# A change to a kernel

A Trainium2 kernel in Tile. Each change is traced through the code before it is run; then its result is given, and at the end why.

## The inputs

From the reference program:

~~~python
kernel_name = 'mk_seq_preln_d2_jaxref_r8_b7c2e4'
~~~

The reference program's inputs, by name, type and shape:

~~~text
L0_attn_x: float32 [8, 1024, 128]
L0_attn_Wq: float32 [256, 128]
L0_attn_Wkv_down: float32 [64, 128]
L0_attn_Wk_up: float32 [256, 64]
L0_attn_Wv_up: float32 [256, 64]
L0_attn_Wo: float32 [128, 256]
L0_ffn_gate_w: float32 [14, 128]
L0_ffn_w1: float32 [14, 128, 256]
L0_ffn_b1: float32 [14, 256]
L0_ffn_w2: float32 [14, 256, 128]
L0_ffn_b2: float32 [14, 128]
L1_attn_Wq: float32 [128, 128]
L1_attn_Wk: float32 [128, 128]
L1_attn_Wv: float32 [128, 128]
L1_attn_Wo: float32 [128, 128]
L1_ffn_router_w: float32 [8, 128]
L1_ffn_W1: float32 [8, 128, 512]
L1_ffn_b1: float32 [8, 512]
L1_ffn_W2: float32 [8, 512, 128]
L1_ffn_b2: float32 [8, 128]
~~~

## The kernel

This version passes the check below. Parts that the changes do not touch are left out, as marked.

~~~python
from contextlib import ExitStack
from types import SimpleNamespace
import concourse.bass as bass
import concourse.tile as tile
from concourse import mybir
from concourse._compat import with_exitstack
F32 = mybir.dt.float32
BF16 = mybir.dt.bfloat16
U32 = mybir.dt.uint32
AF = mybir.ActivationFunctionType
ALU = mybir.AluOpType
AX = mybir.AxisListType
PSUM = bass.MemoryType.PSUM
P = 128
NB = 8
T = 1024
D = 128
CPB = T // P
NCHUNK = NB * CPB
# ... lines 20 to 23 left out
E0, F0 = 14, 256
K0 = F0 // P
CAP0 = NB * T
TW0 = 256
TI0 = TW0 // P
NT0 = 2 * NB * T // TW0 + E0 - 1
SOONER = 6
NT0_SOON = (2 * SOONER * T - E0 * (TW0 - 1)) // TW0
# ... lines 32 to 34 left out
ROWS0 = E0 * REG0 + TW0
B_W1, B_W2, B_B1, B_B2 = 0, F0, F0 + K0 * D, F0 + K0 * D + K0
B_END = B_B2 + D
# ... lines 38 to 49 left out
BLK = 512
CPK = BLK // P
NBLK = NB * T // BLK
NT1 = NB * T // TW0 + E1 - 1
# ... lines 54 to 64 left out
C_TW = C_E0 + E0
# ... lines 66 to 69 left out
def tile_two_layers(
    ctx: ExitStack,
    tc: tile.TileContext,
    x, wq, wkd, wku, wvu, wo0, gate, blob0,
    wq1, wkv1, wo1, router, blob1, consts, out,
):
    nc = tc.nc
    keep = ctx.enter_context(tc.tile_pool(name="keep", bufs=1))
    stat = ctx.enter_context(tc.tile_pool(name="stat", bufs=2))
    xs = []
    for b in range(NB):
        xb = keep.tile([P, CPB, D], F32, name=f"x{b}", tag=f"x{b}")
        xs.append(xb)
# ... lines 83 to 93 left out
    ones = keep.tile([P, P], F32, name="ones")
    nc.gpsimd.memset(ones, 1.0)
    mhalf = keep.tile([P, CPB], F32, name="mhalf")
    nc.gpsimd.memset(mhalf, -0.5)
    ones_b = ones.bitcast(BF16)
# ... lines 99 to 113 left out
    xT = [None] * NB
    mvs = [keep.tile([P, CPB, 2], F32, name=f"mv{b}", tag=f"mv{b}") for b in range(NB)]
    rstds = [keep.tile([P, CPB], F32, name=f"rs{b}", tag=f"rs{b}") for b in range(NB)]
    def filled(tab, name, rest, ne, grid=None):
        per = CAP0 // TW0
# ... lines 119 to 127 left out
        nc.vector.tensor_tensor_scan(upto, ones[:, :ne], tiles, 0.0, ALU.mult, ALU.add)
# ... lines 129 to 160 left out
        before, soon.base, soon.taken = (tab.tile([P, ne], F32, name=f"{name}0") for name in ("before", "base", "taken"))
# ... lines 162 to 170 left out
    class Shelf:
        def __init__(self, board=None):
            self.board, self.at = board, 0
        def tile(self, shape, dtype, name=None, **kw):
            n = 1
            for size in shape[1:]:
                n *= size
            part = self.board[:shape[0], self.at:self.at + n]
            self.at += n
            if dtype != F32:
                part = part.bitcast(dtype)
            if len(shape) == 3:
                part = part.rearrange("p (a b) -> p a b", a=shape[1])
            return part
    def looked_up(table, nt, engine, top):
        held = {}
        def value(j):
# ... lines 188 to 194 left out
            return held.pop(j)
        return value
    def behind(ins, name, kind=mybir.DependencyClass.NoSync):
        tc.add_manual_dep(
            ins, name, mybir.DependencyInfo(kind, mybir.DependencyReason.DATA), reason="the order of issue"
        )
    layer0 = ctx.enter_context(ExitStack())
    routes = layer0.enter_context(tc.tile_pool(name="routes", bufs=1))
    dram = ctx.enter_context(tc.tile_pool(name="dram", bufs=1, space=bass.MemoryType.DRAM))
    rows_in = dram.tile([ROWS0, D], F32, name="rows_in")
    rows_out = dram.tile([NT0 * TW0, D], F32, name="rows_out")
    shares = routes.tile([P, 2, NB, CPB], F32, name="shares")
    counts = routes.tile([P, E0], F32, name="counts")
# ... lines 208 to 213 stand in the diff
    ranks = tab0.tile([P, 2, NB, CPB], F32, name="ranks")
    def tiles0(blob, tables, work, bank, first, last):
        engines = mybir.EngineType.SP, mybir.EngineType.DVE
        tops = E0 * REG0, E0 - 1
        looks = {}
        def look(j, i):
            soon = j < NT0_SOON
            if (soon, i) not in looks:
                looks[soon, i] = looked_up(
                    (tables.soon if soon else tables.rest)[i], NT0_SOON if soon else last - NT0_SOON,
                    engines[i], tops[i],
                )
            return looks[soon, i](j if soon else j - NT0_SOON)
        def fetch(j):
            r = look(j, 0)
            t = work.tile([P, TI0, D], F32, name="xr", bufs=6)
# ... lines 230 to 235 stand in the diff
            return t
        def stage(j):
            e = look(j, 1)
            t = work.tile([P, 1, B_END], F32, name="wt", bufs=4)
            vec.tensor_copy(t, blob[:, bass.ds(e, 1), :])
            return t[:, 0, :]
        def turn(t):
# ... lines 243 to 248 left out
        def hidden0(w, xt):
            g = work.tile([P, K0, TW0], F32, name="g", bufs=3)
            for k in range(K0):
# ... lines 252 to 255 left out
                nc.scalar.activation(g[:, k, :], ps, AF.Gelu, bias=w[:, B_B1 + k:B_B1 + k + 1])
# ... lines 257 to 273 left out
        made, ahead = [], [fetch(j) for j in range(first, min(first + 4, last))]
        weights = [stage(j) for j in range(first, first + 2)]
        t = ahead.pop(0)
        ready = [(t, turn(t))]
        yield
        for j in range(first, last):
            if j + 4 < last:
                ahead.append(fetch(j + 4))
            if j + 2 < last:
                weights.append(stage(j + 2))
            if ahead:
                t = ahead.pop(0)
                ready.append((t, turn(t)))
            (t, xt), w = ready.pop(0), weights.pop(0)
            made.append((j, t, w, hidden0(w, xt)))
            if len(made) > 1:
                output0(*made.pop(0))
            if j + 1 == last:
                output0(*made.pop(0))
            yield
    with ExitStack() as ph:
# ... lines 295 to 304 stand in the diff
        hand = ctx.enter_context(ExitStack())
        hand.enter_context(tc.manual_schedule(
            engines={mybir.EngineType.PE, mybir.EngineType.DVE, mybir.EngineType.Activation}
        ))
        def pinned(f, *args, **kw):
            return tc.keep_in_program_order(f(*args, **kw))
        wkd_sb = wts.tile([R0, D], F32, name="wkd_sb")
        nc.scalar.dma_start(out=wkd_sb, in_=wkd)
# ... lines 313 to 320 left out
        gate_sb = wts.tile([P, E0], F32, name="gate_sb")
# ... lines 322 to 329 left out
        def load_rest():
            for b in range(2, NB):
                pinned(nc.sync.dma_start, out=xs[b], in_=x[b].rearrange("(c p) d -> p c d", p=P))
            nil = work.tile([P, TI0 * D], F32, name="nil", tag="nums", bufs=2)
            pinned(nc.gpsimd.memset, nil, 0.0)
            pinned(
                nc.gpsimd.dma_start,
                out=rows_in[:E0 * REG0, :].rearrange("(e r) d -> e r d", e=E0)[:, :TW0, :].rearrange(
                    "e (p i) d -> p e (i d)", i=TI0
                ),
                in_=nil.unsqueeze(1).to_broadcast([P, E0, TI0 * D]),
            )
            pinned(
                nc.gpsimd.dma_start,
                out=rows_in[E0 * REG0:, :].rearrange("(p i) d -> p (i d)", i=TI0), in_=nil,
            )
            main = NT0_SOON + NT0_MAIN
            pinned(
# ... lines 348 to 351 left out
        vs, outs = {}, {}
        qTs, kTs, nmps, nbs = {}, {}, {}, {}
        def bank(shape=(P, BLK), name="big"):
            return big.tile(list(shape), F32, name=name, tag="big")
        class Norm:
            def __init__(self, b, c0, n, xn, xt):
                self.b, self.c0, self.n, self.xn, self.xt = b, c0, n, xn, xt
                self.off = stat0.tile([P, n], F32, name=f"off{n}", bufs=3)
                self.st = stat0.tile([P, n, 6], F32, name=f"bnst{n}", bufs=2)
# ... lines 361 to 365 left out
            def power(self):
                cs = slice(self.c0, self.c0 + self.n)
                ve = stat0.tile([P, self.n], F32, name=f"ve{self.n}")
                vec.tensor_scalar(ve, mvs[self.b][:, cs, 1], LN_EPS, None, ALU.add)
                def root():
                    pinned(nc.gpsimd.tensor_tensor, rstds[self.b][:, cs], ve, mhalf[:, :self.n], ALU.pow)
# ... lines 372 to 377 left out
            def scaled(self, i, shared=False):
                for j in (i, i + 1):
                    c = self.c0 + j
                    if shared and j % 2:
                        vec.tensor_scalar(
                            self.xn[:, c, :], xs[self.b][:, c, :], mvs[self.b][:, c, 0:1],
# ... lines 384 to 386 left out
                    nc.scalar.activation(
                        self.xn[:, c, :], xs[self.b][:, c, :], AF.Identity, bias=self.off[:, j:j + 1],
                        scale=rstds[self.b][:, c:c + 1],
                    )
            def turned(self, i, n=CPK):
                tp = bank((P, n, P), "tp")
                for j in range(n):
                    nc.tensor.transpose(tp[:, j, :], self.xn[:, self.c0 + i + j, :], ident)
                c = self.c0 + i
                nc.scalar.copy(self.xt[:, c * P:(c + n) * P], tp.rearrange("p c t -> p (c t)"))
        def combined_weights():
            ps = bank((P, 2, 8 * HD0), "lat")
            for i, w in enumerate((wku_sb, wvu_sb)):
                nc.tensor.matmul(ps[:, i, :], lhsT=wkd_sb, rhs=w, start=True, stop=True)
            return [lambda w=w, i=i: nc.scalar.copy(w, ps[:, i, :]) for i, w in enumerate((wk_sb, wv_sb))]
# ... lines 402 to 411 left out
        def project(n, of_k, h):
# ... lines 413 to 417 left out
            cols = slice(h * BLK, (h + 1) * BLK)
# ... lines 419 to 421 left out
        def largest(n, qc, kb, heads):
            if n not in nmps:
                nmps[n] = stat0.tile([P, 4, CPB, 2], F32, name="nmp")
                nbs[n] = work.tile([P, T], BF16, name="nb")
            for h in heads:
                r = slice(32 * h, 32 * h + 32)
                ps = bank()
                nc.tensor.matmul(
                    ps, lhsT=qTs[n][r, qc * P:(qc + 1) * P], rhs=kTs[n][r, kb * BLK:(kb + 1) * BLK],
# ... lines 431 to 434 left out
        def spread(n, qb):
            nm = stat0.tile([P, 4, CPK], F32, name="nm")
            spreading.append((n, qb, nm))
            vec.tensor_reduce(nm, nmps[n][:, :, qb * CPK:(qb + 1) * CPK, :], AX.X, ALU.min)
        def split():
            n, qb, nm = spreading[0]
            whole = nm.rearrange("p h c -> p c h")
            rest = stat0.tile([P, CPK, 4], F32, name="rest_m", bufs=1)
# ... lines 443 to 446 left out
        def spread_rows():
            n, qb, nm = spreading.pop(0)
# ... lines 449 to 453 left out
            nc.scalar.copy(nbs[n][:, qb * BLK:(qb + 1) * BLK], ps.rearrange("p c t -> p (c t)"))
        def scores(n, qb, kc, e, heads):
            cols = slice(qb * BLK, (qb + 1) * BLK)
            for h in heads:
                r = slice(32 * h, 32 * h + 32)
                r3 = slice(32 * h, 32 * h + 3)
                st = bank(name="st")
                nc.tensor.matmul(st, lhsT=ones_h[r3, :], rhs=nbs[n][r3, cols], start=True, stop=False)
                nc.tensor.matmul(
                    st, lhsT=kTs[n][r, kc * P:(kc + 1) * P], rhs=qTs[n][r, cols], start=False, stop=True
                )
                nc.scalar.activation(e[:, h, :], st, AF.Exp, scale=SCALE0)
        nums, dens, tops = {}, {}, []
        def weigh(n, qb, kc, e, half=None):
            b, g = divmod(n, 2)
            if kc == 0 and half != 1:
                nums[n, qb] = pvd.tile([P, BLK], F32, name="num")
            cols = slice(0, BLK) if half is None else slice(half * BLK // 2, (half + 1) * BLK // 2)
            for h in range(4):
                c0 = (4 * g + h) * HD0
                nc.tensor.matmul(
                    nums[n, qb][32 * h:32 * h + 32, cols], lhsT=vs[b][:, kc, c0:c0 + HD0], rhs=e[:, h, cols],
                    start=kc == 0 and half != 1, stop=kc == CPB - 1 and half != 0,
                )
        def add_up(n, qb, e, first, last):
            if first:
                dens[n, qb] = bank(name="den")
            for h in range(4):
                nc.tensor.matmul(
                    dens[n, qb][32 * h:32 * h + 32, :], lhsT=ones[:, :HD0], rhs=e[:, h, :], start=first, stop=last
                )
        def settle(n, qb, late=False):
            b, g = divmod(n, 2)
            if (b, 0) not in outs:
                outs[b, 0] = work.tile([P, 2, T], F32, name="outT", bufs=1)
            out_b, top, den = outs[b, 0], tops.pop(0), dens.pop((n, qb))
            few = stat0.tile([P, BLK // 32], F32, name="few")
            def invert():
                turned = work.tile([P, BLK // 32, 32], F32, name="dens", bufs=1)
                vec.transpose(turned.rearrange("p c d -> p (c d)"), den)
                vec.reciprocal(few, turned[:, :, 0])
            def divide():
                s = work.tile([P, BLK // 32, 32], F32, name="dens", bufs=1)
                vec.transpose(s, few.unsqueeze(2).to_broadcast([P, BLK // 32, 32]))
                def multiply():
                    args = out_b[:, g, qb * BLK:(qb + 1) * BLK], top, s.rearrange("p c d -> p (c d)"), ALU.mult
                    if late:
                        vec.tensor_tensor(*args)
                    else:
                        pinned(nc.gpsimd.tensor_tensor, *args)
                return multiply
            return invert, divide
        def numerator(n, qb):
            s = work.tile([P, BLK], F32, name="nums", bufs=2)
            nc.scalar.copy(s, nums.pop((n, qb)))
            tops.append(s)
        moving = []
        restart = wts.tile([P, E0, CPB + 1], F32, name="restart")
        nc.gpsimd.memset(restart, 1.0)
        nc.gpsimd.memset(restart[:, :, 0], 0.0)
        class Finish:
            def __init__(self, b, c0, n):
                self.b, self.c0, self.n = b, c0, n
                self.shape = [P, n, E0]
                self.flat = "p c e -> p (c e)"
                self.copy = nc.scalar.copy if n == CPB else vec.tensor_copy
                self.stat = stat0
                self.kept = {} if not c0 else {
                    name: routes.tile([P, CPK, *rest], F32, name=f"{name}_late")
                    for name, rest in (("pr", (E0,)), ("top2", ()))
                }
            def project(self, i, n=CPK):
                b, c0 = self.b, self.c0 + i
                ps = bank((P, n, D), "op")
                for j in range(n):
                    c = c0 + j
                    for g in range(2):
                        nc.tensor.matmul(
                            ps[:, j, :], lhsT=outs[b, 0][:, g, c * P:(c + 1) * P], rhs=wo0_sb[:, g, :],
                            start=g == 0, stop=g == 1,
                        )
                xv = xs[b][:, c0:c0 + n, :]
                return lambda: vec.tensor_tensor(xv, ps, xv, ALU.add)
# ... lines 537 to 543 stand in the diff
            def tile(self, name, shape=None, **kw):
                if self.stat is not stat0:
                    return self.stat.tile(shape or self.shape, F32, name=f"{name}_late", bufs=1)
                return stat0.tile([P, CPB, *(shape or self.shape)[2:]], F32, name=name, **kw)[:, :self.n]
            def logits(self):
                lg = bank(self.shape, "lg")
                for j in range(self.n):
                    c = self.c0 + j
# ... lines 552 to 564 left out
            def exponentials(self):
                self.ex = self.tile("ex")
                nc.scalar.activation(self.ex, self.pr, AF.Exp)
            def indices(self):
                return cst[:, C_I14:C_I14 + E0].unsqueeze(1).to_broadcast(self.shape)
# ... lines 570 to 575 left out
            def first(self):
# ... lines 577 to 596 left out
            def exponential2(self):
                self.e2 = self.tile("e2", [P, self.n])
                nc.scalar.activation(self.e2, self.top2, AF.Exp)
# ... lines 600 to 604 left out
            def weights(self):
# ... lines 606 to 609 left out
                for k, p in enumerate((self.p1, self.p2)):
                    vec.tensor_tensor(shares[:, k, self.b, self.c0:self.c0 + self.n], p, s, ALU.mult)
            both = None
            def start_count(self):
                self.both = stat0.tile([P, E0, CPB + 1], F32, name="both", bufs=1)
# ... lines 615 to 617 left out
            def count(self):
                n = self.n
                ahead = stat0.tile([P, E0, CPB + 1], F32, name="ahead", bufs=1)
# ... lines 621 to 634 left out
            def rank(self):
                ps = bank([P, E0, self.n], "rk")
# ... lines 637 to 639 left out
                nc.tensor.matmul(
                    ps.rearrange("p e c -> p (e c)"), lhsT=ones, rhs=self.ahead, start=False, stop=True
                )
                def pick():
                    self.picks = []
                    for oh in (self.oh1, self.oh2):
                        pick = self.tile("cand")
                        vec.tensor_tensor(pick, ps.rearrange("p e c -> p c e"), oh, ALU.mult)
                        self.picks.append(pick)
                return pick
            def place(self, k):
                n, b, c0, xn = self.n, self.b, self.c0, self.xn
                at = stat0.tile([P, CPB], U32, name=f"at{k}")
                mine = ranks[:, k, b, c0:c0 + n]
                vec.tensor_reduce(mine, self.picks[k], AX.X, ALU.add)
                to = self.tile("to", [P, n])
                vec.scalar_tensor_tensor(
                    to, chosen[:, k, b, c0:c0 + n], float(UNIT * REG0), mine, ALU.mult, ALU.add
                )
                vec.tensor_scalar(at[:, :n], to, float(TW0), None, ALU.add)
                def move(j, spaced):
                    ins = nc.gpsimd.indirect_dma_start(
                        out=rows_in, out_offset=bass.IndirectOffsetOnAxis(ap=at[:, j:j + 1], axis=0),
                        in_=xn[:, c0 + j, :], in_offset=None,
# ... lines 664 to 669 stand in the diff
                    tc.keep_in_program_order(ins)
                    if spaced:
                        behind(ins.ins, last_dve[0], mybir.DependencyClass.Sync)
                    last_move[:] = [ins.ins.name]
                moving.extend(lambda spaced, j=j: move(j, spaced) for j in range(n))
            def places(self):
                for k in range(2):
                    self.place(k)
        blocks = [(n, qb) for n in range(2 * NB - 2) for qb in range(2)]
        blocks += [(2 * NB - 2, 0), (2 * NB - 1, 0), (2 * NB - 2, 1), (2 * NB - 1, 1)]
        LEAD = 24
        HALVES = 16
        STEPS = len(blocks) * HALVES
        def smax_step(j):
# ... lines 684 to 689 stand in the diff
        weights_ready = combined_weights()
        for f in norms:
            f.stats(0, CPK)
            f.power()()
        for f in norms:
            f.offset()
            for i in range(0, CPK, 2):
                f.scaled(i, shared=True)
            f.turned(0)
            weights_ready.pop(0)()
        for of_k, h in ((False, 0), (True, 0), (True, 1)):
            project(0, of_k, h)
        xn = work.tile([P, CPB, D], F32, name="xn", bufs=1)
        xT[1] = work.tile([P, T], F32, name="xT")
        norm = Norm(1, 0, CPB, xn, xT[1])
# ... lines 705 to 716 left out
        for j in range(LEAD):
# ... lines 718 to 723 left out
            if j % 2:
                for _ in range(2):
                    if beside:
                        beside.pop(0)()
        assert not beside
        todo, beside, aside, apart = ({h: [] for h in range(STEPS)} for _ in range(4))
        def at(h, f, *args):
            todo[h].append(lambda: f(*args))
        def product(h, f, *args):
            beside[h].append(lambda: f(*args))
        def small(h, f, *args):
            aside[h].append(lambda: f(*args))
        def two(h, f, *args):
            apart[h].append(lambda: f(*args))
# ... lines 738 to 742 left out
        def start_norm(b):
            prepared[b].xn = work.tile([P, CPB, D], F32, name="xn", bufs=1)
# ... lines 745 to 755 left out
        def frame(f):
            h0 = 2 * CPB * 4 * f
            b = f + 2
            if b < NB:
                for i, k in enumerate((18, 20, 24, 26)):
# ... lines 761 to 763 left out
            if b < NB:
                if b > 1:
# ... lines 766 to 771 left out
                    for i, k in enumerate((15, 17, 19, 25)):
# ... lines 773 to 776 left out
        def complete(b, h0):
            f, norm = Finish(b, 0, CPB), []
            last = b == NB - 2
            for i, k in enumerate((1, 3, 10, 11)):
                product(h0 + 2 * k + 1, f.project, 2 * i, 2)
            at(h0 + 8, lambda: norm.append(f.norm()))
            for i, k in enumerate((4, 8, 12, 13) if last else (4, 8, 12, 16)):
                at(h0 + 2 * k, lambda i=i: norm[0].stats(2 * i))
            root_of(lambda: norm[0], *((h0 + 26, h0 + 28) if last else (h0 + 32, h0 + 34)))
            two(h0 + (30 if last else 38), lambda: norm[0].offset())
            for i, h in enumerate((31, 31, 32, 32) if last else (41, 42, 43, 44)):
                at(h0 + h, lambda i=i: norm[0].scaled(2 * i))
            product(h0 + (33 if last else 47), turn_both, lambda: norm[0])
            product(h0 + (35 if last else 49), f.logits)
            if last:
                steps = (
                    (37, f.first), (37, f.exponentials), (38, f.second), (39, f.third), (40, f.fourth),
# ... lines 794 to 800 left out
            for h, *step in (
                (54, f.first), (62, f.second), (66, f.third), (70, f.fourth), (78, f.count), (86, f.place, 0),
# ... lines 803 to 810 left out
        def last_half():
            h0, f, norm = 64 * (NB - 1) + 1, Finish(NB - 1, 0, CPK), []
            product(h0 + 46, f.project, 0)
            at(h0 + 47, lambda: norm.append(f.norm()))
# ... lines 815 to 823 left out
            for h, step in zip((52, 53, 53, 54, 55, 55, 56, 59, 60, 60), (
                f.first, f.exponentials, f.second, f.third, f.fourth, f.exponential2, f.count, f.places, f.softmax,
# ... lines 826 to 829 left out
        def soon_total():
            ps = bank((P, E0), "tot")
            nc.tensor.matmul(ps, lhsT=ones, rhs=counts, start=True, stop=True)
            def less():
                soon.rest = tab0.tile([P, E0], F32, name="rest0")
# ... lines 835 to 837 left out
        def soon_step():
            if not steps:
                grid = work.tile([P, E0, CAP0 // TW0], F32, name="dens", bufs=1)
                steps.append(first_tiles(tab0, soon, NT0_SOON, E0, grid))
# ... lines 842 to 847 left out
        for f in range(NB):
            frame(f)
        last_half()
        h0 = 64 * (NB - 1)
# ... lines 852 to 855 left out
        def settle_soon(h, n, qb, wait):
            invert, divide = settle(n, qb, h + LEAD >= STEPS)
# ... lines 858 to 861 left out
        def summed(h, n, qb, e):
            add_up(n, qb, e, True, True)
            settle_soon(h, n, qb, 5 if h + LEAD + 5 < STEPS else 2)
        SPLIT = 5
        weighing, follow, tie = None, [], []
        h = 0
        for n, qb in blocks:
            for kc in range(CPB):
# ... lines 870 to 876 stand in the diff
                            ahead.append(split)
                        for piece in ahead:
                            piece()
                            tie = last_dve[:]
                        for piece in follow + todo.pop(h):
                            if piece:
                                piece()
# ... lines 884 to 891 stand in the diff
                    if quiet:
                        for piece in follow + [piece() for piece in pieces]:
                            if piece:
                                piece()
                        follow, pieces, split_product = [], [], True
                    for piece in todo.pop(h, ()):
                        piece()
                    if spreading and h % HALVES == 2 * SPLIT + 3:
                        pieces.append(spread_rows)
                    follow += [piece() for piece in pieces]
                    if quiet:
                        if hp == 0:
                            weigh(*weighing)
                            if weighing[2] == CPB - 1:
                                numerator(*weighing[:2])
                        elif h + LEAD > STEPS + 2:
                            pn, pqb, pkc, pe = weighing
# ... lines 909 to 914 stand in the diff
                        if not split_product:
                            if hp == 0:
                                weigh(*weighing)
                        else:
                            weigh(*weighing, half=hp)
                        if hp == split_product and weighing[2] == CPB - 1:
# ... lines 921 to 927 stand in the diff
                                first[:, i, :], e[:, i, :], ALU.add,
                            )
                            if tie:
                                behind(ins.ins, tie.pop(), mybir.DependencyClass.Sync)
                        if kc > 1:
                            pinned(nc.gpsimd.dma_start, out=total, in_=first, accum_op=ALU.add)
                        if kc == CPB - 1:
                            product(h + 12, summed, h + 12, n, qb, total)
                    if hp == 1:
                        weighing = (n, qb, kc, e)
                        if kc % 2 == 0:
                            first = e
                    if moving and (quiet or h % 4 == 2):
                        moving.pop(0)(quiet)
                    if not quiet and h % HALVES == (HALVES - 1 - LEAD) % HALVES:
                        spread(*blocks[(h + LEAD) // HALVES])
                    h += 1
        assert not follow and not tie
        n, qb = blocks[-1]
        add_up(n, qb, weighing[3], False, True)
# ... lines 948 to 958 stand in the diff
        )
        by_hand = {mybir.EngineType.PE, mybir.EngineType.DVE, mybir.EngineType.Activation}
# ... lines 961 to 967 stand in the diff
        invert, divide = settle(n, qb, True)
        def divided():
            divide()()
        def projected():
            f.project(0)()
        def measured():
            norm.stats(0, CPK)
# ... lines 975 to 981 left out
        def chosen_once():
            f.first()
# ... lines 984 to 992 left out
        def rest_total():
            ps = bank((P, E0), "tot")
            nc.tensor.matmul(ps, lhsT=ones, rhs=counts, start=True, stop=True)
            rest, tables0.base = (tile_work.tile([P, E0], F32, name=f"{name}_rest") for name in ("rest", "base"))
            nc.vector.scalar_tensor_tensor(rest, soon.taken, float(-TW0), ps, ALU.mult, ALU.add)
            _, tables0.upto = filled(tile_work, "_rest", rest, E0)
            nc.vector.scalar_tensor_tensor(tables0.base, tables0.upto, float(-TW0), ps, ALU.mult, ALU.add)
        def rest_leads():
            tables0.lead, tables0.hop = leads(tile_work, "_rest", tables0.base, E0)
        def rest_of_tiles():
            tables0.both = of_tiles(tile_work, "_rest", tables0.lead, tables0.hop, tables0.upto, E0)
# ... lines 1004 to 1007 left out
        def places():
            final, limit, back = (tile_work.tile([P, E0], F32, name=name) for name in ("final", "limit", "back"))
# ... lines 1010 to 1014 left out
            shape = [P, half, E0]
            for b in range(0, NB, 2):
                for k in range(2):
# ... lines 1018 to 1021 left out
                    nc.vector.tensor_tensor(
                        pick, of_expert, cst[:, C_I14:C_I14 + E0].unsqueeze(1).to_broadcast(shape), ALU.is_equal
# ... lines 1024 to 1026 left out
                    for name, of in (("to", final), ("lm", limit), ("bk", back)):
                        nc.vector.tensor_tensor(part, pick, of.unsqueeze(1).to_broadcast(shape), ALU.mult)
                        mine.append(tile_work.tile([P, half], F32, name=name, bufs=1))
# ... lines 1030 to 1045 left out
        ):
            piece()
            next(run)
            if moving:
                moving.pop(0)(True)
        while moving:
            next(run)
            moving.pop(0)(True)
    wts1 = ctx.enter_context(tc.tile_pool(name="c_w", bufs=1))
# ... lines 1055 to 1072 left out
    def make_layer1():
# ... lines 1074 to 1077 left out
        nc.gpsimd.memset(nil1[:, :, 2 * D:], float(NB * T))
# ... lines 1079 to 1086 left out
    def join_router():
# ... lines 1088 to 1091 left out
        nc.tensor.matmul(summed, lhsT=ones, rhs=router_sb, start=True, stop=True)
# ... lines 1093 to 1102 left out
    def warm():
        row = wts1.tile([P, D], F32, name="unread")
# ... lines 1105 to 1110 left out
    nc.vector.tensor_scalar(over0, tables0.upto[0:1, E0 - 1:], float(-NT0_MAIN), 0.0, ALU.add, ALU.max)
    placing = places()
    for i, _ in enumerate(run):
# ... lines 1114 to 1127 left out
    with tc.If(crowd0 > 0):
        with ExitStack() as ph:
            crowd_work = ph.enter_context(tc.tile_pool(name="f_work", bufs=2, reuse_waits="tile"))
            with tc.manual_schedule(engines=by_hand):
                for _ in tiles0(blob, tables0, crowd_work, bank, NT0_SOON + NT0_MAIN, NT0):
                    pass
    layer0w.close()
    pv = keep.tile([P, E1, NCHUNK], F32, name="pv")
    late = ctx.enter_context(tc.tile_pool(name="late", bufs=1))
# ... lines 1137 to 1150 left out
    class Tiles1:
        def __init__(self, numbers, last, held, bank, copy, soon=False):
            self.held, self.bank, self.copy, self.soon = held, bank, copy, soon
            self.row_of = looked_up(numbers[0], last, mybir.EngineType.SP, E1 * REG0)
            self.expert_of = looked_up(numbers[1], last, mybir.EngineType.DVE, E1 - 1)
# ... lines 1156 to 1192 left out
        def output(self, j, t, w, g):
# ... lines 1194 to 1207 left out
            for i in range(TI0):
                ins = nc.gpsimd.indirect_dma_start(
                    out=out_rows, out_offset=bass.IndirectOffsetOnAxis(ap=at[:, i:i + 1], axis=0),
                    in_=y[:, i, :], in_offset=None, bounds_check=NB * T - 1, oob_is_err=False,
# ... lines 1212 to 1216 left out
    rows_kept = ctx.enter_context(ExitStack())
    shelves = rows_kept.enter_context(tc.tile_pool(name="c_row", bufs=1))
    with ExitStack() as ph:
        work = ph.enter_context(tc.tile_pool(name="c_work", bufs=2))
        pa = ph.enter_context(tc.tile_pool(name="c_pa", bufs=4, space=PSUM))
        stat1 = ph.enter_context(tc.tile_pool(name="c_stat", bufs=2))
        pk = ph.enter_context(tc.tile_pool(name="c_pk", bufs=1, space=PSUM))
        pm = ph.enter_context(tc.tile_pool(name="c_pm", bufs=3, space=PSUM))
        ph.enter_context(tc.manual_schedule(
# ... lines 1226 to 1237 left out
        def stats(p, back=False):
# ... lines 1239 to 1254 left out
            ins = tc.keep_in_program_order(nc.gpsimd.tensor_tensor(rs, ve, mhalf[:, :PAIR], ALU.pow)).ins
            if gathered[0] == PAIR * NPAIR:
                for name in since:
                    behind(ins, name)
# ... lines 1259 to 1269 left out
        def normalise(dst, p):
            off, rs = norms.pop(p)
# ... lines 1272 to 1279 left out
        def behind_within(ins):
            if products:
                behind(ins, products.pop(), mybir.DependencyClass.Sync)
# ... lines 1283 to 1320 left out
        def front_norm(p):
            xns[p] = xn = work.tile([P, PAIR, D], F32, name="xn")
            normalise(xn, p)
        def front_transposed(p):
            xTs[p] = xt = work.tile([P, TP], F32, name="xTp", bufs=3)
            transposed(xt, xns.pop(p))
        def front_project(p):
            qks[p] = qk = work.tile([P, 2, TP], F32, name="qk", bufs=4)
            ps = pm.tile([P, 2, TP], F32, name="qk_ps", tag="pm")
            for i, w in enumerate((wq1_sb, wkv_sb[:, :D])):
# ... lines 1331 to 1335 left out
        def keys_values(p):
            ps = pm.tile([P, PAIR, D + E1], F32, name="v_ps", tag="pm")
            xt = xTs.pop(p)
# ... lines 1339 to 1354 left out
        def logits_in(p):
            x1r = stat1.tile([P, PAIR, E1], F32, name="x1r", bufs=4)
            nc.vector.tensor_tensor(
                x1r, x1rs[p], spreads.pop(p).unsqueeze(2).to_broadcast([P, PAIR, E1]), ALU.mult
# ... lines 1359 to 1405 left out
        def within(p):
            oT = pm.tile([P, PAIR, 2, 2, SUB], F32, name="oT", tag="pm")
            am = ams.pop(p)
            for i in range(PAIR):
                for j in range(4):
                    hi, lo = divmod(j, 2)
                    for g in range(4):
                        last = nc.tensor.matmul(
# ... lines 1414 to 1417 left out
            products[:] = [last.ins.name]
            oTs[p] = work.tile([P, PAIR, 2, 2 * SUB], F32, name="oTs")
            nc.scalar.copy(oTs[p], oT.rearrange("p c r l t -> p c r (l t)"))
        def turned(p):
            os_[p] = o = pm.tile([P, PAIR, 2, 4, 2, VW], F32, name="o", tag="pm")
            oT = oTs.pop(p)
            for i in range(PAIR):
                for _, s in halves():
                    cols = slice(i * P + SUB * s, i * P + SUB * s + SUB)
                    state = states.pop((p, i, s)).rearrange("p (l r g m) -> p l r g m", l=2, r=2, g=4)
# ... lines 1428 to 1437 left out
        def divide(p):
            o = os_.pop(p)
# ... lines 1440 to 1459 left out
        def project_out(p):
            attT = atts.pop(p)
            b, cs = at_pair(p)
            py = pm.tile([P, PAIR, D + E1], F32, name="py", tag="pm")
# ... lines 1464 to 1473 left out
            nc.vector.tensor_tensor(lgs[b][:, cs, :], py[:, :, D:], x1rs.pop(p), ALU.add)
# ... lines 1475 to 1478 left out
        class Route:
# ... lines 1480 to 1482 left out
            def tile(self, name, shape=None):
                return stat1.tile([P, CPB, *(shape or self.shape)[2:]], F32, name=name, bufs=1)[:, :self.n]
# ... lines 1485 to 1492 left out
            def exponentials(self):
# ... lines 1494 to 1496 left out
                nc.scalar.activation(self.ex, self.pr, AF.Exp)
# ... lines 1498 to 1551 left out
        def move(row, at, c, late, engine):
# ... lines 1553 to 1563 left out
            last = next(i for i in reversed(program) if i.engine == ins.engine and i.name not in moves)
# ... lines 1565 to 1575 left out
        def scatter(n, engine=None):
# ... lines 1577 to 1602 left out
        first, second = (Route(NB - 1, c0, CPB // 2) for c0 in (0, CPB // 2))
# ... lines 1604 to 1608 left out
        def soon_total1():
            shelf.board = keep.tile([P, CPB * D], F32, name="shelf", tag="x0")
# ... lines 1611 to 1645 left out
                        "to": low.tile([P, TI0], U32),
# ... lines 1647 to 1813 left out
    with ExitStack() as ph:
        def rest_tiles1(main, first, last):
            work = main.enter_context(tc.tile_pool(name="d_work", bufs=2, reuse_waits="tile"))
            px = main.enter_context(tc.tile_pool(name="d_px", bufs=2, space=PSUM, reuse_waits="tile"))
            ph_ps = main.enter_context(tc.tile_pool(name="d_ph", bufs=4, space=PSUM, reuse_waits="tile"))
            py_ps = main.enter_context(tc.tile_pool(name="d_py", bufs=2, space=PSUM, reuse_waits="tile"))
# ... lines 1820 to 1861 left out
def dropped(ph, tc, nc, v):
    res = ph.enter_context(tc.tile_pool(name="e_res", bufs=1))
    work = ph.enter_context(tc.tile_pool(name="e_work", bufs=2))
    psum = ph.enter_context(tc.tile_pool(name="e_ps", bufs=2, space=PSUM))
    ones, pv = v.ones, v.pv
# ... lines 1867 to 1888 left out
    room = work.tile([P, E1], F32, name="room")
    nc.vector.tensor_scalar(room, count(above), -1.0, float(CAP1), ALU.mult, ALU.add)
    at = res.tile(full, F32, name="at")
    nc.vector.tensor_tensor(at, pv, wide(thr), ALU.is_equal)
    flat = "p e c -> p (e c)"
    before = psum.tile(full, F32, name="pc", tag="pc")
    nc.tensor.matmul(before.rearrange(flat), lhsT=v.below, rhs=at.rearrange(flat), start=True, stop=True)
    total = psum.tile(full, F32, name="pc", tag="pc")
    nc.tensor.matmul(total.rearrange(flat), lhsT=ones, rhs=at.rearrange(flat), start=True, stop=True)
# ... lines 1898 to 1911 left out
    to = res.tile([P, NCHUNK], F32, name="to_d")
# ... lines 1913 to 1934 left out
        py = psum.tile([P, CPK, D], F32, name="py")
# ... lines 1936 to 1972 left out
def kernel(**inputs):
# ... lines 1974 to 2019 left out
    for name, v in given.items():
        v = np.ascontiguousarray(v)
        arrays[f"in_{name}"] = v
        args.append(nc.dram_tensor(f"in_{name}", v.shape, mybir.dt.from_np(v.dtype), kind="ExternalInput").ap())
    args.append(nc.dram_tensor("out_x", (NB, T, D), F32, kind="ExternalOutput").ap())
# ... lines 2025 to 2028 left out
~~~

## The check

Each version is built for the chip and then run in the instruction-level simulator with its race detector on. The run must end, and the outputs must be finite and agree with the reference within bounds. A version can fail by a data race, a semaphore race, a deadlock, NaN or inf, wrong values, a read of memory that it has not written, or a refusal by the build. The simulator fills memory that was never written with NaN and refuses most reads of bytes that still belong to an earlier tile. Tile gives a tile its slot at its first write; tiles of one tag take their slots in the order in which the code first writes them, while other ready work may be reordered; a deadlock over slots is found when the kernel is built.

## Change 1, to the kernel above

~~~diff
--- before.py
+++ after.py
@@ -208,6 +208,7 @@
     nc.gpsimd.memset(counts, 0.0)
     found = routes.tile([P, NB, 2, CPB], U32, name="found")
     last_move = []
+    early_moves = []
     layer0w = ctx.enter_context(ExitStack())
     tab0 = layer0w.enter_context(tc.tile_pool(name="b_tab", bufs=1, side="right"))
     chosen = tab0.tile([P, 2, NB, CPB], F32, name="chosen")
@@ -230,6 +231,8 @@
             ins = tc.keep_in_program_order(nc.sync.dma_start(
                 out=t, in_=rows_in[bass.ds(r, TW0), :].rearrange("(p i) d -> p i d", i=TI0)
             )).ins
+            while early_moves:
+                behind(ins, early_moves.pop(), mybir.DependencyClass.Sync)
             if j < NT0_SOON:
                 tc.declare_no_dep(ins, group="late_rows", reason="whole tiles of earlier rows")
                 tc.add_to_no_dep_group("fetched", ins)
@@ -295,10 +298,24 @@
         wts = ph.enter_context(tc.tile_pool(name="a_w", bufs=1))
         work = ph.enter_context(tc.tile_pool(name="a_work", bufs=2))
         powers = ph.enter_context(ExitStack())
-        exps = [
-            powers.enter_context(tc.tile_pool(name=f"a_exps{i}", bufs=n, side="right")) for i, n in enumerate((1, 2, 4))
-        ]
-        exps[0].tile([P, E0 * B_END - 4 * 4 * BLK], F32, name="room")
+        board = layer0w.enter_context(
+            tc.tile_pool(name="blob", bufs=1, side="right")
+        ).tile([P, E0 * B_END], F32, name="blob")
+        blob = board.rearrange("p (e c) -> p e c", e=E0)
+        exps = powers.enter_context(tc.tile_pool(name="a_exps", bufs=4, side="right"))
+        EXP = 4 * BLK
+        shelf0 = {
+            name: [board[:, at:at + EXP].rearrange("p (h t) -> p h t", h=4) for at in ats]
+            for name, ats in (("e", (0, EXP)), ("total", (E0 * B_END - 2 * EXP, E0 * B_END - EXP)))
+        }
+        FREE = (E0 * B_END - 2 * EXP) // B_END
+        uses = {"e": 0, "total": 0}
+        def shelved(name):
+            uses[name] += 1
+            return shelf0[name][uses[name] % 2]
+        def load_experts(first, last):
+            for e in range(first, last):
+                pinned(nc.sync.dma_start, out=blob[:, e, :], in_=blob0[:, e, :])
         stat0 = ph.enter_context(tc.tile_pool(name="a_stat", bufs=2))
         big = layer0w.enter_context(tc.tile_pool(name="a_big", bufs=7, space=PSUM))
         pvd = ph.enter_context(tc.tile_pool(name="a_pvd", bufs=1, space=PSUM))
@@ -537,7 +554,8 @@
             def norm(self):
                 b = self.b
                 if (b, 1) not in outs:
-                    outs[b, 1] = work.tile([P, CPB, D], F32, name="xn2", bufs=2)
+                    last = b == NB - 1
+                    outs[b, 1] = work.tile([P, CPB, D], F32, name="xn" if last else "xn2", bufs=2 - last)
                     xT[b] = work.tile([P, T], F32, name="xT")
                 self.xn = outs[b, 1]
                 return Norm(b, self.c0, self.n, self.xn, xT[b])
@@ -664,6 +682,8 @@
                     )
                     tc.declare_no_dep(ins.ins, group="rows_in", reason="rows are distinct")
                     tc.add_to_no_dep_group("rows_in", ins.ins)
+                    if b == SOONER - 1:
+                        early_moves.append(ins.ins.name)
                     if b >= SOONER:
                         tc.declare_no_dep(ins.ins, group="fetched", reason="whole tiles of earlier rows")
                         tc.add_to_no_dep_group("late_rows", ins.ins)
@@ -684,6 +704,7 @@
             n, qb = blocks[j // HALVES]
             i = j % HALVES
             largest(n, qb * CPK + i // 4, (i // 2) % 2, (0, 1) if i % 2 else (2, 3))
+        nc.scalar.activation(stat0.tile([P, 1], F32, name="unread"), ones[:, :1], AF.Exp)
         xn = work.tile([P, CPB, D], F32, name="xn", bufs=1)
         xT[0] = work.tile([P, T], F32, name="xT")
         norms = [Norm(0, c0, CPK, xn, xT[0]) for c0 in (0, CPK)]
@@ -870,7 +891,12 @@
                 for hp in range(2):
                     quiet = h + LEAD >= STEPS
                     if hp == 0:
-                        e = exps[1 if h // 2 % 6 > 3 else 2].tile([P, 4, BLK], F32, name="e")
+                        if h + LEAD == STEPS:
+                            load_experts(0, FREE)
+                        if h // 2 % 6 > 3 and not quiet:
+                            e = shelved("e")
+                        else:
+                            e = exps.tile([P, 4, BLK], F32, name="e")
                     ahead = apart.pop(h)
                     if hp == 0 and not quiet:
                         if spreading and h % HALVES == 2 * SPLIT:
@@ -884,8 +910,8 @@
                         follow = []
                         split_product = not beside[h + 1]
                     if not quiet:
+                        scores(n, qb, kc, e, (2 * hp, 2 * hp + 1))
                         smax_step(h + LEAD)
-                        scores(n, qb, kc, e, (2 * hp, 2 * hp + 1))
                     elif hp == 0:
                         scores(n, qb, kc, e, range(4))
                     pieces = beside.pop(h) + aside.pop(h)
@@ -909,6 +935,7 @@
                             add_up(pn, pqb, pe, pkc == (CPB // 2 if (pn, pqb) != blocks[-1] else 0), pkc == CPB - 1)
                             if (pn, pqb) != blocks[-1] and pkc == CPB - 2:
                                 add_up(pn, pqb, total, False, False)
+                                load_experts(FREE, E0)
                             if pkc == CPB - 1:
                                 settle_soon(h, pn, pqb, 2)
                     elif weighing is not None:
@@ -921,7 +948,7 @@
                             numerator(*weighing[:2])
                     if kc % 2 == 1 and hp == 1 and not quiet:
                         if kc == 1:
-                            total = exps[0].tile([P, 4, BLK], F32, name="total", bufs=2)
+                            total = shelved("total")
                         for i in range(4):
                             ins = pinned(
                                 nc.gpsimd.tensor_tensor, (total if kc == 1 else first)[:, i, :],
@@ -948,11 +975,6 @@
         weigh(*weighing)
         powers.close()
         hand.close()
-        blob = layer0w.enter_context(
-            tc.tile_pool(name="blob", bufs=1, side="right", reuse_waits="tile")
-        ).tile([P, E0, B_END], F32, name="blob")
-        for e in range(E0):
-            pinned(nc.sync.dma_start, out=blob[:, e, :], in_=blob0[:, e, :])
         tiling = layer0w.enter_context(ExitStack())
         tile_work = tiling.enter_context(
             tc.tile_pool(name="b_work", bufs=2, side="right", reuse_waits="tile")
@@ -961,7 +983,7 @@
         hand.enter_context(tc.manual_schedule(engines=by_hand))
         tables0 = SimpleNamespace(soon=soon.numbers)
         run = tiles0(blob, tables0, tile_work, bank, 0, NT0_SOON + NT0_MAIN)
-        nc.scalar.activation(stat0.tile([P, 1], F32, name="unread0"), ones[:, :1], AF.Gelu)
+        nc.scalar.activation(stat0.tile([P, 1], F32, name="unread0"), weighing[3][:, 3, :1], AF.Gelu)
         f = late_half = Finish(NB - 1, CPK, CPK)
         norm = f.norm()
         numerator(n, qb)
~~~

### Trace

1. The hunks in order.
- Hunk 1 adds the list `early_moves`.
- Hunk 2: `fetch` gains Sync edges to the names in `early_moves`.
- Hunk 3: three `a_exps` pools and `room` give way to one tile `board` [P, E0*B_END] in a `layer0w` pool, its view `blob`, one pool `a_exps` with bufs=4, four shelf views, `shelved` and `load_experts`.
- Hunk 4: `Finish.norm` for b = 7 takes name `xn`, bufs=1.
- Hunk 5: moves of batch 5 are recorded in `early_moves`.
- Hunk 6: a warm-up Exp into a new tile `unread`.
- Hunk 7: `load_experts(0, FREE)` at h + LEAD == STEPS; `e` comes from the shelf or from `exps`.
- Hunk 8: `scores` moves ahead of `smax_step`.
- Hunk 9: `load_experts(FREE, E0)` after the `add_up` of `total`.
- Hunk 10: `total` is shelved.
- Hunk 11: the old `blob` pool and loads are removed.
- Hunk 12: the Gelu warm-up reads `weighing[3][:, 3, :1]`.

2. Geometry. B_W2 = 256, B_B1 = 512, B_B2 = 514, B_END = 642. The board has 14*642 = 8988 columns and EXP = 2048. The `e` shelves are columns 0..2047 and 2048..4095. The `total` shelves are 4892..6939 and 6940..8987, so all four are disjoint. FREE = 4892 // 642 = 7. Experts 0..6 cover 0..4493, over both `e` shelves and short of 4892. Experts 7..13 cover 4494..8987, over both `total` shelves. The 14 experts fill the board.

3. Space. Before: `room` 8988 - 8192 = 796 columns, `total` 2*2048, `e` 2*2048 and 4*2048, together 796 + 16384 = 17180. After: 8988 + 8192 = 17180. The right-side pools of the attention phase use the same space. Afterwards the board stays, as the old `blob` did, and `exps` closes with `powers.close()`. The board's pool is opened on `layer0w` between `tab0` and `big`, and on the right side `exps` lies above it and closes first. The order nests.

4. Shelved `e`. There are 32 blocks, STEPS = 512, and quiet starts at h = 488. With s = h // 2, the shelf is taken when s % 6 is 4 or 5. s = 4 gives uses 1, shelf 1; s = 5 gives shelf 0; s = 10 gives shelf 1 again. A shelf is rewritten six steps later, matching the old two-slot pool. The readers of step s are `weigh` at step s+1 and the GpSimd adds and `accum_op` DMA at the odd kc of the pair. All are written into the program before step s+6. With one tile, program order defines the data, and Tile tracks RAW, WAR and WAW by the tile's access history. No reader sees a later value.

5. Pool `e` in the quiet part. The last shelved steps are 238 and 239; 240..243 use the pool. Step 244 is now a pool tile although 244 % 6 = 4, and takes the slot of step 240. Block 30 is steps 240..247. Steps 240, 241 are added into `total`, and 242, 243 are added and accumulated at h = 487. From 244 to 254, each tile is read by `weigh` at hp 0 and `add_up` at hp 1 of the next step. Could a fifth live tile be needed? At step s only s and s-1 are live, so four slots suffice and no slot cycle forms.

6. `load_experts(0, 7)` at h = 488. The last shelf users, steps 238 and 239, are read by h = 480 or 481, earlier in the program. The DMAs are WAR-ordered behind them. From h = 488 `not quiet` is false, so nothing writes columns 0..4095 again. The `total` shelves are untouched by this load.

7. Shelved `total`. Block k takes its shelf at kc == 1, h = 16k + 3, with uses k + 1. Its sum is queued by `product(h + 12, summed, ...)` at kc == 7, h = 16k + 15, so it is read at 16k + 27. The same shelf is rewritten by block k + 2 at 16k + 35. The lambda holds the view of its own shelf, so the value read is right. Block 29 is read at h = 491, on shelf 0. Block 30 writes shelf 1 at h = 483, whose previous owner, block 28, was read at 475. Block 31 is wholly quiet and takes no shelf.

8. `load_experts(7, 14)`. The branch needs h + 24 > 514 and hp = 1. At h = 491 `weighing` holds kc 4 of block 30, which starts the group. pkc == 6 comes at h = 495, where `add_up(pn, pqb, total, False, False)` reads shelf 1, and the load follows it in the program. Is it run once? Block 31 is excluded by `!= blocks[-1]`, and block 29 ends before 491, so yes. Is block 29's `summed` ahead of it? It sits in `beside[491]` and is run by `[piece() for piece in pieces]` at h = 491. No reader of a `total` remains after h = 495. The head of each shelf has been written before its first read, and all 14 experts are loaded before `stage` first reads `blob`.

9. Queue order. The loads are pinned on the sync queue, and they wait on PE, GpSimd and DMA work written earlier. `fetch` comes later on the same queue. No edge points backwards, so no cycle follows from them.

10. `early_moves`. Batch 5 appends 16 names as its moves run from `moving`. The first `fetch` pops those present and waits on them. These are extra waits from a later to an earlier instruction; the `declare_no_dep` lines are unchanged. Many waits on one DMA are Tile's to lower, and the Trainium skill does not say a limit for it.

11. Tag `xn` for b = 7. The tag has bufs=1 at every use, and 2 - True = 1 agrees. Its other users are the first norms of batches 0..7, whose `turned` reads end in `frame(6)`. The first write for b = 7 comes in `last_half`, near h = 449 + 47 or later. The schedule of `start_norm` is partly left out, but `b = f + 1 < NB` bounds it to f ≤ 6, h below about 400. The slot is free by then. The tile lives until the last moves, inside `ph`, and no later `xn` of `work` is printed. The late half reuses `outs[7, 1]`. `xn2` loses one user.

12. `scores` before `smax_step`. `scores` reads `nbs[n]`, written by `spread_rows` earlier; `smax_step(h + 24)` works on the block one and a half ahead and writes `nmps`. `spread` is called at the end of the step, after both. Only the rotation of tag `big` shifts within a step: two `st` banks, then two `largest` banks. Each is freed by a reader written right behind it, the Exp for `st`. Longer-held banks such as `den` see the same four allocations per step, so seven banks still turn. The first `nmps` or `nb` of a group is allocated slightly later, which only eases the slots.

13. Warm-ups. The Exp reads `ones`, set by memset, and writes [P, 1] in SBUF; it is legal on ScalarE. The Gelu reads `weighing[3]`, the tile of step 255, fully written by `scores(..., range(4))`; its values are finite exponentials. This read is traced after `powers.close()`. Does it meet another tile's bytes? `tile_work` opens on the right side over the old `exps` range, with `reuse_waits="tile"`. The generator `run` has not advanced at that line, so no `tile_work` write precedes the read in the program. Releases are generated per tile from all accessors after tracing, which would put the reuse behind this read. Whether the builder accepts an access after the pool closes, and whether the reuse wait counts it, is not shown; the Trainium skill does not say.

14. Weighing. The shelves, the two loads and the tag change all close on printed lines, and the right-side space is unchanged. The riskiest new access is the Gelu read of `weighing[3]` after its pool closed. It is closed by its place ahead of the first `next(run)` and by the per-tile release; a refusal or an unordered reuse there remains possible but is not shown. The second risk, the overwrite of the `total` shelves, is closed by `add_up(pn, pqb, total, False, False)` standing before `load_experts(FREE, E0)`. The forecast is a pass.

Verdict before the run: it passes the check (chance of passing: 66 in 100).

### Result

The version passed the check. It also gave the right result on a Trainium2 chip.

## Why change 1 passed

A near version failed with a data race:

~~~text
RaceCondition: Single-core race (core 0)
READ(rows_in_98) without proper synchronization with prior op WRITE(rows_in_98) that updates DMASW4_49 to 368, but this READ only waited on DMASW4_49 >= 352. Both are SDMA packets (numbered per (queue, engine) ring, over the whole run, in the order their producers registered them): prior is packet #180 on SWDGE queue 0 (qPoolDynamic) engine 3; current is packets on HWDGE queue of SP (qSPDynamicHW) engines 0,1,2,3,4,5,6,7,8,9,10,11,12,13,14,15 (#24 on engine 0): different DMA queues, and nothing but a waited semaphore orders packets across queues. Remedy: wait the earlier DMA's semaphore before [cut]
[cut]
~~~

From that version to this one:

~~~diff
--- before.py
+++ after.py
@@ -209,4 +209,5 @@
     found = routes.tile([P, NB, 2, CPB], U32, name="found")
     last_move = []
+    early_moves = []
     layer0w = ctx.enter_context(ExitStack())
     tab0 = layer0w.enter_context(tc.tile_pool(name="b_tab", bufs=1, side="right"))
@@ -231,4 +232,6 @@
                 out=t, in_=rows_in[bass.ds(r, TW0), :].rearrange("(p i) d -> p i d", i=TI0)
             )).ins
+            while early_moves:
+                behind(ins, early_moves.pop(), mybir.DependencyClass.Sync)
             if j < NT0_SOON:
                 tc.declare_no_dep(ins, group="late_rows", reason="whole tiles of earlier rows")
@@ -680,4 +683,6 @@
                     tc.declare_no_dep(ins.ins, group="rows_in", reason="rows are distinct")
                     tc.add_to_no_dep_group("rows_in", ins.ins)
+                    if b == SOONER - 1:
+                        early_moves.append(ins.ins.name)
                     if b >= SOONER:
                         tc.declare_no_dep(ins.ins, group="fetched", reason="whole tiles of earlier rows")
~~~

The weakest place is `fetch`, whose `nc.sync.dma_start` reads `rows_in` after the `indirect_dma_start` moves wrote it from GpSimd. The Trainium skill, "DMA: Bandwidth & Descriptors", gives the rule: a DMA that reads what an earlier DMA wrote must wait for that DMA's full completion increment. The message agrees.

The near version lacks `early_moves`. Its read on the SP queue waited for `DMASW4_49 >= 352`, while a write on the Pool queue raises it to 368: one DMA's 16 short. The write is likely a move of batch 5, the last below `SOONER`; the message names no batch. The moves are declared independent in group `rows_in`, and early fetches drop their edge to `late_rows`, so likely no tracked edge reached that move.

`behind(ins, early_moves.pop(), mybir.DependencyClass.Sync)` closes this: the fetch waits on the recorded batch 5 moves, 2 × 8 = 16 in all. The wait holds the issuing sequencer, and `tc.keep_in_program_order` puts later fetches behind it.

The original kernel passed without these edges. It was likely covered by the tag `xn2`: batch 7's tile took the slot of batch 5's there, so its first write waited for the batch 5 moves, which read that tile; the change gives batch 7 the tag `xn`. That explanation is not run.

The trace in hindsight. The pass was reached without naming the line that secures it. Step 10 counted 16 names correctly but treated them as "extra waits" and asked only about their direction and their number on one DMA; the near version races without them. Step 14 says "The riskiest new access is the Gelu read"; the risk that a run shows is the `fetch` read of `rows_in`. Step 9 tested the moved loads for cycles, and step 11 never asked which wait left with the old slot of `xn2`.

Steps 2 to 8 recount correctly and carry the shelf argument. Step 11 rested on left-out scheduling lines, step 13 on unshown builder behaviour. Step 14 is therefore wrong to say that the tag change closes on printed lines: the calls of `start_norm` are not printed. The result settles that the read after `powers.close()` and the many waits on one DMA both build and pass.

To carry over. When DMAs are moved, or a tile changes its tag, ahead of a DMA that reads a DRAM buffer carrying `declare_no_dep` groups, list every earlier writer of the rows that it reads and find what makes the read wait for its completion.
